# A change to a kernel

A Trainium2 kernel in raw Bass. Each change is traced through the code before it is run; then its result is given, and at the end why.

## The inputs

From the reference program:

~~~python
kernel_name = 'mk_cond_resid_d2_seqx_r2_c74ad0'
~~~

The reference program's inputs, by name, type and shape:

~~~text
x: float32 [16, 512, 512]
itok_B_0_8: int32 [16]
itok_B_0_7: int32 [16]
L0_cond_W1: float32 [10, 512, 128]
L0_cond_b1: float32 [10, 128]
L0_cond_W2: float32 [10, 128, 512]
L0_cond_b2: float32 [10, 512]
L0_cond_gamma: float32 [10, 512]
L0_cond_beta: float32 [10, 512]
L1_cond_W1: float32 [512, 2048]
L1_cond_b1: float32 [2048]
L1_cond_W2: float32 [2048, 384]
L1_cond_b2: float32 [384]
L1_cond_We: float32 [8, 2048, 128]
L1_cond_be: float32 [8, 128]
~~~

## The kernel

This version passes the check below. Parts that the changes do not touch are left out, as marked.

~~~python
import numpy as np
import concourse.bass as bass
from concourse import mybir
P = 128
class Pair:
    def __init__(self, index):
        self.index = index
    def batch(self, b):
        return self.index * 2 + b
    def count(self, per_pair, extra):
        return self.index * per_pair + extra
    def front(self, per_pair, extra):
        return (self.index - 1) * per_pair + extra
def build(nc, xT, x, lang, expert, a_w1, a_b1, a_w2, a_b2, a_gamma, a_beta,
# ... lines 15 to 18 left out
    BATCHES, TOK, D = x.shape
    HID = m_b1.shape[0] * m_b1.shape[1]
    SHARED, PART = m_w2.shape[1], m_we.shape[-1]
    LANGS, EXPERTS = a_w1.shape[0], m_we.shape[0]
    PAIRS = BATCHES // 2
    KC = D // P
    TT = TOK // P
    HC = HID // P
    GROUPS = HC // 2
    WIDE = PART + SHARED + PART
# ... lines 29 to 56 left out
    aw = sb("aw", [P, 2, 2, D], f32r)
    aw_raw = sb("aw_raw", [P, 2, 2, D], f32, "aw")
# ... lines 59 to 63 left out
    x1 = sb("x1", [P, 2, TT, D])
    resid = sb("resid", [P, 2, TT, D])
    xs = sb("xs", [P, TT, D])
    vecs = sb("vecs", [P, 3, D])
    m_bias = sb("m_bias", [P, 2, D])
# ... lines 69 to 86 left out
    w2_kept = nc.dram_tensor("w2_kept", [GROUPS, P, 2, 2, SHARED], f32r, kind="Internal").ap()
    x1_turned = nc.dram_tensor("x1_turned", [PAIRS, 2, TT, KC, P, P], f32, kind="Internal").ap()
    up_a, up_b, up_c = (nc.alloc_psum_tensor(f"up_{n}", [P, TOK], f32) for n in "abc")
    down = [nc.alloc_psum_tensor(f"down{t}", [P, D], f32) for t in range(TT)]
# ... lines 91 to 101 left out
    in_b1, in_vec, in_gamma, in_mb = (sems(n, 2) for n in ("in_b1_", "in_vec", "in_gamma", "in_mb"))
# ... lines 103 to 118 left out
    dve_xlo, dve_h0lo, b_low, dve_t = (sem(n) for n in ("dve_xlo", "dve_h0lo", "b_low", "dve_t"))
    pool_var = sem("pool_var")
    dve_u, dve_st, dve_mv, dve_var, dve_gm, dve_x1 = (
        sem(n) for n in ("dve_u", "dve_st", "dve_mv", "dve_var", "dve_gm", "dve_x1"))
    dve_out = sems("dve_out", 2)
    dve_w1, dve_w2 = sem("dve_w1"), sem("dve_w2")
    pool_c, pool_ident, aw_rounded, aw_split = sem("pool_c"), sem("pool_ident"), sem("aw_rounded"), sem("aw_split")
    pool_xb, pool_rstd, pool_res = sem("pool_xb"), sem("pool_rstd"), sem("pool_res")
# ... lines 127 to 135 left out
    pairs = [Pair(n) for n in range(PAIRS)]
    first, last_pair = pairs[0], pairs[-1]
# ... lines 138 to 145 left out
    def b21_raw(c):
        return resid[:, 0, c, :]
# ... lines 148 to 159 left out
    def vec_tile(m, b, n):
        return resid[:, 1, n, :] if m is first and b == 1 else vecs[:, n, :]
    B2, GAMMA, BETA = range(3)
    def before(i):
        return pairs[i.index - 1]
# ... lines 165 to 169 left out
    def group_done(eng, pr, b, k):
        if k % 2 == 0:
            eng.wait_ge(pe_h[b], pr.count(GROUPS // 2, k // 2 + 1))
        else:
            eng.wait_ge(pe_y[b], pr.count(2 * GROUPS, TT * (k // 2 + 1)))
    def slots_free(eng, i, b, k):
        if k >= 2:
            group_done(eng, i, b, k - 2)
        elif i is not first:
# ... lines 179 to 182 left out
    FIRST_BANKS = down, (up_b, up_c, aux, down[0])
    FIRST_B11, FIRST_B21 = (down[3], down[1]), (down[2], down[1])
    FIRST_B12, FIRST_B22 = (down[3], up_b), (aux, down[0])
    FIRST_C = up_a, down[2], down[1], up_c
    WARMING = 12, 2, 0, 0
    def three_passes(eng, bank, a_hi, a_lo, b_hi, b_lo, opens, closes):
        eng.matmul(bank, a_hi, b_hi, start=opens, stop=False, skip_group_check=True)
        eng.matmul(bank, a_hi, b_lo, start=False, stop=False, skip_group_check=True)
        return eng.matmul(bank, a_lo, b_hi, start=False, stop=closes, skip_group_check=True)
# ... lines 192 to 247 left out
    def pe_p1(eng, i, m, k):
        if i is pairs[1] and k == 0:
            eng.wait_ge(pool_w1, 3)
        elif i is not first:
# ... lines 252 to 261 left out
    def pe_p5(eng, i, m, k):
# ... lines 263 to 265 left out
        if i is pairs[1] and k == 0:
# ... lines 267 to 296 left out
    def tile_columns(pr, b, k, h, part, t):
        return g[:, b, k % 2, h, part, t * P:(t + 1) * P]
    def pe_down(eng, pr, b, k, halves=range(2)):
        opens, closes = k % 2 == 0, k % 2 == 1
        if pr is first:
            eng.wait_ge(dve_w2, k + 1)
        else:
            eng.wait_ge(dve_w2, GROUPS)
            eng.wait_ge(in_w2[k % 2], pr.count(8 * GROUPS, 16 * (k // 2 + 1)))
        eng.wait_ge(pool_e[b], pr.count(GROUPS, k + 1))
        cols = slice(b * PART, b * PART + D)
        for h in halves:
            eng.wait_ge(dve_glo[b], pr.count(2 * GROUPS, 2 * k + h + 1))
            for t in range(TT):
                if opens and h == 0:
                    if b == 1:
                        eng.wait_ge(dve_out[0], pr.count(4 * GROUPS, 2 * TT * (k // 2) + 2 * (t + 1)))
                    elif pr is first and k == 0:
                        eng.wait_ge(act_gelu, 4)
                        eng.wait_ge(act_b12, 2)
                        eng.wait_ge(dve_t, 6)
                    else:
                        eng.wait_ge(dve_out[1], pr.count(2 * GROUPS, TT * (k // 2 - 1) + t + 1))
                last = three_passes(eng, down[t][:, :], tile_columns(pr, b, k, h, HI, t), tile_columns(pr, b, k, h, LO, t),
# ... lines 321 to 326 left out
    def pe_adapter_up(eng, m, b, k, bank=aux):
        if k == 0:
            eng.wait_ge(aw_split, m.front(4, 2 * b + 1))
            if b == 0 and m is pairs[1]:
                eng.wait_ge(dve_t, 5)
# ... lines 332 to 357 left out
    def pe_first_x_part(eng, b, t, k):
# ... lines 359 to 367 left out
        if b == 1 and k == 0 and t == 3:
            eng.wait_ge(dve_x1, 1)
# ... lines 370 to 390 left out
    def pe_transpose(eng, m, b, c, bank=aux):
        for t in range(TT):
            last = eng.transpose(bank[:, t * P:(t + 1) * P], x1[:, b, t, c * P:(c + 1) * P], ident[:, :])
        last.then_inc(pe_tr[b], 1)
    def pe_first_transpose(eng, of, c, bank):
        for t in range(TT):
            col = (of == B21) * 2 * P + c * P
            last = eng.matmul(bank[:, t * P:(t + 1) * P], x1[:, 0, t, col:col + P], ident[:, :], is_transpose=True,
# ... lines 399 to 407 left out
    def pe_first_b12(eng, t):
        eng.wait_ge(dve_x1, TT + t + 1)
        for c in range(2):
            last = eng.matmul(FIRST_B12[c][:, t * P:(t + 1) * P], x1[:, 1, t, c * P:(c + 1) * P], ident[:, :],
# ... lines 412 to 435 left out
    def pe_step(eng, i, m, k):
# ... lines 437 to 443 left out
        if k % 2 == 0:
            if k >= 2:
                pe_down(eng, i, 0, k - 1)
            elif i is not first:
                pe_down(eng, before(i), 0, GROUPS - 1)
        else:
            if k >= 2:
                pe_down(eng, i, 1, k - 2)
            elif i is not first:
# ... lines 453 to 467 left out
        if k % 2 == 0:
            if k >= 2:
                pe_down(eng, i, 1, k - 2)
            elif i is not first:
                pe_down(eng, before(i), 1, GROUPS - 2)
        elif i is last_pair and k == GROUPS - 1:
# ... lines 474 to 491 left out
    def act_g(eng, i, k, tile):
# ... lines 493 to 495 left out
        elif tile == C11:
            eng.wait_ge(pe_p[2], seven(i, k + 1))
        elif tile == C12:
            eng.wait_ge(dve_c12, seven(i, k + 1))
        elif tile == C22:
# ... lines 501 to 507 left out
        eng.activation(values, source, ACT.Gelu, bias=m_b1_sb[:, j:j + 1]).then_inc(act_gelu, 1)
# ... lines 509 to 519 left out
    def act_relu(eng, m, b, bank=aux):
# ... lines 521 to 523 left out
        if m is not first:
            eng.wait_ge(pe_a2, m.count(2 * TT, b * TT))
            if b == 0:
                eng.wait_ge(dve_t, m.count(8, 0))
# ... lines 528 to 558 left out
    def act_first_b12_copy(eng, c, bank):
        eng.wait_ge(pe_tr[1], c + 1)
        eng.wait_ge(dve_t, c + 1)
# ... lines 562 to 573 left out
    def act_t_hi(eng, m, of, c):
        eng.wait_ge(dve_t, m.count(8, T_ORDER.index((of, c)) + 1))
# ... lines 576 to 583 left out
    def act_w2_hi(eng, k):
        eng.wait_ge(in_w2[k % 2], 16 * (k // 2 + 1))
        eng.copy(w2[:, k % 2, :, HI, PART:D], w2_raw[:, k % 2, :, LO, PART:D]).then_inc(act_w2hi, 1)
# ... lines 587 to 615 left out
    def act_step(eng, i, m, k):
# ... lines 617 to 620 left out
            return
        if k > 0:
            act_g(eng, i, k - 1, C21)
        elif i is not first:
            act_g(eng, before(i), GROUPS - 1, C21)
        if i is not first and k < GROUPS - 1 and (k > 0 or before(i) is not first):
            load_w1(eng, i, k + 1)
        act_seed_b(eng, i, k)
        if k > 0:
            act_keep_p5(eng, i, k)
        if k == 1:
            act_keep_u2(eng, i, k)
        if i is first and k % 2 == 1:
            act_w2_hi(eng, k - 1)
        if k == 0 and before(i) is first:
            act_next_blocks(eng, i)
        if k == 0 and i is not first:
            if before(i) is not first:
                for c in range(2):
                    act_t_hi(eng, i, T3, c)
            for c in range(2):
                act_block_hi(eng, i, B22, c)
            if before(i) is first:
                load_w1(eng, i, k + 1)
                for c in range(2):
                    act_t_hi(eng, i, T3, c)
            act_keep_p5(eng, i, k)
            if m:
                act_aw_hi(eng, m, 0, 0)
            act_keep_u2(eng, i, k)
            for c in range(2):
                act_t_hi(eng, i, T4, c)
        if m:
            if k in (2, 4):
                act_relu(eng, m, k // 2 - 1)
            if k in (1, 2, 3):
                b, c = ADAPTER_UP[k]
                act_xT_hi(eng, m, b, c)
                act_xT_hi(eng, m, b, c + 1)
            if k > 0 and k in ADAPTER_WEIGHTS:
                act_aw_hi(eng, m, *ADAPTER_WEIGHTS[k])
            if k == GROUPS - 1:
                for c in range(2):
                    act_block_hi(eng, m, B11, c)
                if i is not first:
                    load_w1(eng, m, 0)
        if k > 1:
            act_keep_u2(eng, i, k)
        if i is first and k == GROUPS - 1:
            act_w1_hi(eng, k + 1)
        act_g(eng, i, k, C11)
        if i is first and k < GROUPS - 1:
            act_w1_hi(eng, k + 1)
        if m and k == GROUPS - 1:
            for c in range(2):
                act_t_hi(eng, m, T1, c)
        if m and k == 0:
            act_xT_hi(eng, m, 0, 0)
            act_xT_hi(eng, m, 0, 1)
        act_g(eng, i, k, C12)
        if i is first and k == GROUPS - 1:
            act_w2_hi(eng, k)
        act_g(eng, i, k, C22)
        if i is first and k in (3, 5):
            act_w2_hi(eng, k)
        if m and k == GROUPS - 1 and i is not first:
            act_next_blocks(eng, m)
    def dve_sum_c12(eng, i, k):
        eng.wait_ge(pe_p[3], seven(i, k + 1))
        eng.wait_ge(act_u2, seven(i, k + 1))
        eng.tensor_tensor(u2[:, :], up_c[:, :], u2[:, :], ALU.add).then_inc(dve_c12, 1)
    def dve_sum_c22(eng, i, k):
        eng.wait_ge(pe_p[7], seven(i, k + 1))
        eng.wait_ge(act_p5, seven(i, k + 1))
        eng.tensor_tensor(q[:, :], up_b[:, :], q[:, :], ALU.add).then_inc(dve_c22, 1)
    def dve_g_lo(eng, i, k, tile):
        b, h = ((0, 0), (1, 0), (1, 1), (0, 1))[tile]
        eng.wait_ge(act_ghi[b], i.count(2 * GROUPS, 2 * k + h + 1))
        eng.tensor_tensor(g[:, b, k % 2, h, LO, :], g_raw[:, b, k % 2, h, LO, :],
                          raw(g[:, b, k % 2, h, HI, :]), ALU.subtract).then_inc(dve_glo[b], 1)
# ... lines 701 to 723 stand in the diff
        eng.wait_ge(act_xhi, m.front(2 * KC, b * KC + k + 1))
        eng.tensor_tensor(tile[:, LO, :], values[:, LO, :], raw(tile[:, HI, :]), ALU.subtract).then_inc(dve_xlo, 1)
    def dve_h0_lo(eng, m, b):
        tile, values = h0_tile(m, b)
        eng.wait_ge(act_h0hi, m.front(2, b + 1))
        eng.tensor_tensor(tile[:, LO, :], values[:, LO, :], raw(tile[:, HI, :]), ALU.subtract).then_inc(dve_h0lo, 1)
    def dve_add_adapter(eng, m, b, t, bank):
        n = b * TT + t + 1
        eng.wait_ge(pe_a2, m.count(2 * TT, n))
        eng.wait_ge(pool_xb, m.front(4 * TT, 2 * n))
        eng.tensor_tensor(x1[:, b, t, :], bank[:, :], x1[:, b, t, :], ALU.add).then_inc(dve_u, 1)
    def dve_moments(eng, m, b, t):
        n = b * TT + t + 1
        eng.wait_ge(dve_u, m.front(2 * TT, n))
        eng.bn_stats(stats[:, :], x1[:, b, t, :]).then_inc(dve_st, 1)
        eng.wait_ge(dve_st, m.count(2 * TT, n))
        eng.memset(spare[:, :], 0.0)
        eng.bn_aggr(mean_var[:, b, t, :], stats[:, :]).then_inc(dve_mv, 1)
        eng.wait_ge(dve_mv, m.count(2 * TT, n))
        eng.tensor_scalar(var_eps[:, n - 1:n], mean_var[:, b, t, 1:2], EPS, None, ALU.add).then_inc(dve_var, 1)
        if t == 0:
            eng.wait_ge(in_gamma[b], m.count(16, 16))
        eng.scalar_tensor_tensor(out=x1[:, b, t, :], in0=x1[:, b, t, :], scalar=mean_var[:, b, t, 0:1],
                                 in1=vec_tile(m, b, GAMMA), op0=ALU.subtract, op1=ALU.mult).then_inc(dve_gm, 1)
    def dve_b2_lo(eng):
        low = slice(LOW_ROW, B2_ROWS)
        eng.wait_ge(pool_b2hi, 1)
        eng.tensor_tensor(b2_row[low, HI, :], b2_row_raw[low, LO, :], raw(b2_row[low, HI, :]),
                          ALU.subtract).then_inc(dve_b2lo, 1)
    def dve_first_x_beta(eng, t):
        eng.wait_ge(pe_x, t + 1)
        if t == 0:
            eng.wait_ge(in_vec[0], 16)
        eng.tensor_tensor(x1[:, 0, t, :], FIRST_BANKS[0][t][:, :], vec_tile(first, 0, BETA),
                          ALU.add).then_inc(dve_first_beta, 1)
    def dve_first_moments(eng, b, t, bank):
        n = b * TT + t + 1
        eng.wait_ge(pe_a2, n)
        eng.bn_stats(stats[:, :], bank[:, :]).then_inc(dve_st, 1)
        eng.wait_ge(dve_st, n)
        eng.memset(spare[:, :], 0.0)
        eng.bn_aggr(mean_var[:, b, t, :], stats[:, :]).then_inc(dve_mv, 1)
        eng.wait_ge(dve_mv, n)
        if t == 0:
            eng.wait_ge(in_gamma[b], 16)
        eng.scalar_tensor_tensor(out=bank[:, :], in0=bank[:, :], scalar=mean_var[:, b, t, 0:1],
                                 in1=vec_tile(first, b, GAMMA), op0=ALU.subtract, op1=ALU.mult).then_inc(dve_gm, 1)
    def dve_first_finish(eng, b, t, bank):
        n = b * TT + t + 1
        if b == 0:
            eng.wait_ge(dve_first_beta, t + 1)
        else:
            eng.wait_ge(pool_first_beta, t + 1)
        eng.wait_ge(pool_rstd, n)
        eng.wait_ge(dve_gm, n)
        eng.scalar_tensor_tensor(out=x1[:, b, t, :], in0=bank[:, :], scalar=rstd[:, n - 1:n],
                                 in1=x1[:, b, t, :], op0=ALU.mult, op1=ALU.add).then_inc(dve_x1, 1)
    def dve_finish(eng, m, b, t):
        n = b * TT + t + 1
        eng.wait_ge(pool_rstd, m.count(2 * TT, n))
        eng.wait_ge(dve_gm, m.count(2 * TT, n))
        eng.scalar_tensor_tensor(out=x1[:, b, t, :], in0=x1[:, b, t, :], scalar=rstd[:, n - 1:n],
                                 in1=xs[:, t, :], op0=ALU.mult, op1=ALU.add).then_inc(dve_x1, 1)
    def dve_finishes(eng, m, k):
        if m and k - 1 in ADAPTER_DOWN:
            b, t = ADAPTER_DOWN[k - 1]
            dve_finish(eng, m, b, t)
            dve_finish(eng, m, b, t + 1)
    def dve_turn(eng, m, b, t):
        n = b * TT + t + 1
        eng.wait_ge(dve_x1, m.count(2 * TT, n))
        if b == 0 and t == 0:
            eng.wait_ge(pe_a1, m.count(2 * KC, 2 * KC))
        if b == 1 and t % 2 == 0:
            eng.wait_ge(kept_turned[0][t // 2], m.front(16 * Q, 16 * Q))
        eng.transpose(turned[:, t, :, :], x1[:, b, t, :].rearrange("p (j r) -> p j r", r=B32)).then_inc(dve_turned, 1)
    def dve_turns(eng, m, b, t):
        dve_turn(eng, m, b, t)
        dve_turn(eng, m, b, t + 1)
    def dve_b_lo(eng, m, of, c, bank=None):
# ... lines 804 to 807 left out
    def dve_t1(eng, m, c):
        block_landed(eng, m, B12, c)
        eng.wait_ge(b_low, b_count(m, B11, c))
        eng.tensor_tensor(t1[:, c, :], b12[:, c, :], t1[:, c, :], ALU.subtract).then_inc(dve_t, 1)
# ... lines 812 to 815 left out
    def dve_first_t1(eng, c):
        eng.wait_ge(act_kept, c + 1)
        eng.wait_ge(act_first_b12, c + 1)
        eng.tensor_tensor(t1[:, c, :], FIRST_B12[c][:, :], t1[:, c, :], ALU.subtract).then_inc(dve_t, 1)
    def dve_first_t4(eng, c):
        eng.wait_ge(pe_first, 4)
        eng.wait_ge(act_kept, 2 + c + 1)
        eng.wait_ge(dve_t, T_ORDER.index((T2, c)) + 1)
        eng.tensor_tensor(bo_raw[:, T4, c, LO, :], b21_raw(c), t2_raw(c), ALU.subtract).then_inc(dve_t, 1)
# ... lines 825 to 828 left out
    def dve_t3(eng, m, c, bank=None):
# ... lines 830 to 836 left out
        eng.tensor_tensor(bo_raw[:, T3, c, LO, :], source, b12[:, c, :], ALU.subtract).then_inc(dve_t, 1)
    def dve_t2(eng, m, c, bank=None):
# ... lines 839 to 843 left out
        eng.wait_ge(dve_t, m.count(8, c + 1))
        source = block_raw(B22, c) if bank is None else bank[:, :]
        eng.tensor_tensor(t2_raw(c), source, t1[:, c, :], ALU.subtract).then_inc(dve_t, 1)
    def dve_t4(eng, m, c):
        block_landed(eng, m, B21, c)
        eng.wait_ge(pe_p[4], seven(m, 0))
        eng.wait_ge(dve_t, m.count(8, T_ORDER.index((T2, c)) + 1))
        eng.tensor_tensor(bo_raw[:, T4, c, LO, :], block_raw(B21, c), t2_raw(c), ALU.subtract).then_inc(dve_t, 1)
    def dve_weight_sums(eng, k):
        w, n = w1_raw[:, k % 2, LO], 0
        eng.wait_ge(in_w1raw[k % 2], 48 * (k // 2 + 1))
        eng.tensor_tensor(w[:, S1, :], a21[:, k % 2, :], w[:, A22, :], ALU.add).then_inc(dve_s, 1)
# ... lines 856 to 864 left out
    def dve_w2_lo(eng, k):
        eng.wait_ge(act_w2hi, k + 1)
        eng.tensor_tensor(w2[:, k % 2, :, LO, PART:D], w2_raw[:, k % 2, :, LO, PART:D],
                          raw(w2[:, k % 2, :, HI, PART:D]), ALU.subtract).then_inc(dve_w2, 1)
# ... lines 869 to 997 left out
    def dve_step(eng, i, m, k):
        if i is first:
            if k == 1:
                dve_second_step(eng, i, m)
            elif k > 1:
# ... lines 1003 to 1006 left out
            dve_g_lo(eng, i, k - 1, C21)
        else:
            dve_g_lo(eng, before(i), GROUPS - 1, C21)
        if k == 0:
            dve_next_blocks(eng, i)
        if m and last:
            for c in range(2):
                dve_b_lo(eng, m, B11, c)
        if m:
            if k in (2, 4):
                dve_h0_lo(eng, m, k // 2 - 1)
            if k in (2, 3):
                b, c = ADAPTER_UP[k]
                dve_xT_lo(eng, m, b, c)
                dve_xT_lo(eng, m, b, c + 1)
        if k == 1 or k > 2:
            dve_g_lo(eng, i, k - 1, C12)
            dve_g_lo(eng, i, k - 1, C22)
        if k % 2 == 0:
            if k >= 2:
                dve_down_sum(eng, i, 0, k - 1)
        else:
            if k >= 2:
                dve_down_sum(eng, i, 1, k - 2)
            else:
                dve_down_sum(eng, before(i), 1, GROUPS - 1)
        if k == 2:
            dve_g_lo(eng, i, k - 1, C12)
            dve_g_lo(eng, i, k - 1, C22)
        if m and k == 5:
            dve_turns(eng, m, 0, 2)
            dve_finish(eng, m, *ADAPTER_DOWN[k - 1])
            dve_sum_c12(eng, i, k)
            b, t = ADAPTER_DOWN[k - 1]
            dve_finish(eng, m, b, t + 1)
        elif m and k == 4:
            dve_sum_c12(eng, i, k)
            dve_finishes(eng, m, k)
        else:
            dve_finishes(eng, m, k)
        if m and k in (5, 6):
            dve_turns(eng, m, 1, 2 * (k - 5))
        if m and k == 1:
            dve_xT_lo(eng, m, 0, 2)
            dve_xT_lo(eng, m, 0, 3)
        if m and last:
            for c in range(2):
                dve_t1(eng, m, c)
        if not (m and k in (4, 5)):
            dve_sum_c12(eng, i, k)
        dve_sum_c22(eng, i, k)
        dve_g_lo(eng, i, k, C11)
        if m and k == 0:
            dve_xT_lo(eng, m, 0, 0)
            dve_xT_lo(eng, m, 0, 1)
        if k == 0:
            dve_g_lo(eng, before(i), GROUPS - 1, C12)
            dve_g_lo(eng, before(i), GROUPS - 1, C22)
        if m and k in ADAPTER_DOWN:
            b, t = ADAPTER_DOWN[k]
            dve_add_adapter(eng, m, b, t, up_a)
            dve_add_adapter(eng, m, b, t + 1, up_c)
            dve_moments(eng, m, b, t)
            dve_moments(eng, m, b, t + 1)
        if m and k == 4:
            dve_turns(eng, m, 0, 0)
        if m and last:
            for c in range(2):
                dve_t2(eng, m, c)
            for c in range(2):
                dve_b_lo(eng, m, B21, c)
        if not m and last:
            dve_g_lo(eng, i, k, C12)
            dve_g_lo(eng, i, k, C22)
    def pool_aw_lo(eng, m, b, n):
        tile, values = aw_tile(m, b, n)
        eng.wait_ge(aw_rounded, m.front(4, 2 * b + n + 1))
        eng.tensor_tensor(tile[:, LO, :], values[:, LO, :], raw(tile[:, HI, :]), ALU.subtract).then_inc(aw_split, 1)
    def pool_biases(eng, m, b, t):
        n = 2 * (b * TT + t)
# ... lines 1087 to 1099 stand in the diff
    def pool_b2_hi(eng):
        eng.wait_ge(in_b2[0], 32)
        eng.tensor_tensor(b2_row[:, HI, :], b2_row_raw[:, LO, :], ones[0:B2_ROWS, 0, :].to_broadcast([B2_ROWS, TOK]),
                          ALU.mult).then_inc(pool_b2hi, 1)
    def pool_first_x_beta(eng, t):
        eng.wait_ge(in_first_x[t], 16)
        if t == 0:
            eng.wait_ge(in_vec[1], 16)
        eng.tensor_tensor(x1[:, 1, t, :], x1[:, 1, t, :], vec_tile(first, 1, BETA), ALU.add).then_inc(pool_first_beta, 1)
    def pool_first_w1_lo(eng, n):
        if n < 2:
            s = slice(n * A22, n * A22 + 2)
            eng.wait_ge(act_first_w, n + 1)
        else:
            s = slice(A11, A22) if n == 2 else slice(A22, S3 + 1)
            eng.wait_ge(act_w1hi, GROUPS)
        eng.tensor_tensor(w1[:, 0, LO, s, :], w1_raw[:, 0, LO, s, :], raw(w1[:, 0, HI, s, :]),
                          ALU.subtract).then_inc(pool_w1, 1)
    def pool_rsqrt(eng, m, b, t):
        n = b * TT + t + 1
        if m is first:
            eng.wait_ge(dve_mv, n)
            eng.tensor_scalar(var_eps[:, n - 1:n], mean_var[:, b, t, 1:2], EPS, None, ALU.add).then_inc(pool_var, 1)
            eng.wait_ge(pool_var, n)
        else:
            eng.wait_ge(dve_var, m.front(2 * TT, n))
        eng.tensor_tensor(rstd[:, n - 1:n], var_eps[:, n - 1:n], minus_half[:, :], ALU.pow).then_inc(pool_rstd, 1)
    def pool_residual(eng, i, b, t):
        eng.wait_ge(dve_x1, i.count(2 * TT, 2 * TT))
        eng.wait_ge(in_mb[b], i.count(16, 32))
# ... lines 1130 to 1140 stand in the diff
        cols = slice(0, PART) if b == 0 else slice(D, WIDE)
        return w2[:, k % 2, :, HI, cols], w2[:, k % 2, :, LO, cols], w2_raw[:, k % 2, :, LO, cols]
    def pool_expert(eng, i, b, k):
        hi, lo, values = expert_tiles(b, k)
        eng.wait_ge(in_e[b][k % 2], i.count(8 * GROUPS, 16 * (k // 2 + 1)))
        if expert_hi_made_by_act(i, b, k):
            eng.wait_ge(act_eh[b], k + b)
        else:
            by_act = 0 if i is first and k == 0 else b + 1
            eng.tensor_copy(hi, values).then_inc(pool_eh[b], 1)
            eng.wait_ge(pool_eh[b], i.count(GROUPS, k + 1) - by_act)
        eng.tensor_tensor(lo, values, raw(hi), ALU.subtract).then_inc(pool_e[b], 1)
    def pool_t_lo(eng, m, of, c):
        eng.wait_ge(act_thi, m.count(8, T_ORDER.index((of, c)) + 1))
        eng.tensor_tensor(bo[:, of, c, LO, :], t_values(of, c), raw(bo[:, of, c, HI, :]),
                          ALU.subtract).then_inc(t_low[of], 1)
    def pool_weight_sums(eng, k):
        w, n = w1_raw[:, k % 2, LO], 4 * max(0, k - 2)
        eng.wait_ge(in_w1raw[k % 2], 48 * (k // 2 + 1))
        eng.tensor_tensor(w[:, S1, :], a21[:, k % 2, :], w[:, A22, :], ALU.add).then_inc(pool_s, 1)
        eng.tensor_tensor(w[:, S3, :], w[:, A11, :], a21[:, k % 2, :], ALU.subtract).then_inc(pool_s, 1)
        eng.wait_ge(pool_s, n + 1)
        eng.tensor_tensor(w[:, S2, :], w[:, S1, :], w[:, A11, :], ALU.subtract).then_inc(pool_s, 1)
        eng.wait_ge(pool_s, n + 3)
        eng.tensor_tensor(w[:, S4, :], w[:, A12, :], w[:, S2, :], ALU.subtract).then_inc(pool_s, 1)
    def pool_roots(eng, m, k):
        if k - 1 in ADAPTER_DOWN:
            b, t = ADAPTER_DOWN[k - 1]
            pool_rsqrt(eng, m, b, t)
            pool_rsqrt(eng, m, b, t + 1)
    def pool_first_step(eng, i, m, k):
        if k == 0:
            for c in range(2):
                pool_t_lo(eng, i, T1, c)
            return
        if k == 1:
# ... lines 1177 to 1191 stand in the diff
            pool_expert(eng, i, 0, 2)
# ... lines 1193 to 1199 stand in the diff
        if k % 2 == 1:
            pool_expert(eng, i, 0, k - 1)
            pool_expert(eng, i, 1, k - 1)
        else:
            pool_expert(eng, i, 1, k - 1)
        if k == 5:
            pool_biases(eng, m, 1, 2)
            pool_biases(eng, m, 1, 3)
        if k == 4:
            eng.wait_ge(aw_split, m.front(4, 3))
            pool_aw_lo(eng, m, 1, 1)
# ... lines 1211 to 1217 stand in the diff
            pool_expert(eng, i, 0, k)
            pool_expert(eng, i, 1, k)
        elif k % 2 == 1:
            pool_expert(eng, i, 0, k)
    def pool_step(eng, i, m, k):
        if i is first:
            pool_first_step(eng, i, m, k)
            return
        if k == 0:
            if before(i) is not first:
                pool_t_lo(eng, i, T3, 0)
                pool_t_lo(eng, i, T3, 1)
            pool_t_lo(eng, i, T4, 0)
            pool_t_lo(eng, i, T4, 1)
            if m:
                pool_aw_lo(eng, m, 0, 0)
        if m:
            pool_roots(eng, m, k)
        if k % 2 == 1:
            pool_expert(eng, i, 0, k - 1)
            pool_expert(eng, i, 1, k - 1)
        elif k > 0:
            pool_expert(eng, i, 1, k - 1)
        if m and k == 2:
            pool_aw_lo(eng, m, 1, 0)
        if k in (1, 2):
            for t in range(TT):
                pool_residual(eng, i, k - 1, t)
        if m:
            if k == 1:
                pool_aw_lo(eng, m, 0, 1)
                pool_expert(eng, i, 0, 1)
            if k in (1, 2):
                pool_biases(eng, m, 0, 2 * (k - 1))
                pool_biases(eng, m, 0, 2 * (k - 1) + 1)
            if k == 4:
                pool_aw_lo(eng, m, 1, 1)
            if k in (4, 5):
                pool_biases(eng, m, 1, 2 * (k - 4))
                pool_biases(eng, m, 1, 2 * (k - 4) + 1)
            if k == GROUPS - 1:
                for of, c in T_ORDER[:2]:
                    pool_t_lo(eng, m, of, c)
        if k % 2 == 1 and not (m and k == 1):
            pool_expert(eng, i, 0, k)
        if k == GROUPS - 1:
            pool_expert(eng, i, 1, k)
            if m:
                for of, c in T_ORDER[2:4]:
                    pool_t_lo(eng, m, of, c)
    def load_xT(eng, m, b, k):
        if m is not first:
            eng.wait_ge(pe_a1, m.count(2 * KC, b * KC + k // 2 * 2))
            if b == 0 and k < 2 and m is not pairs[1]:
                eng.wait_ge(b_low, m.count(6, 0))
                eng.wait_ge(dve_t, m.count(8, 0))
        eng.dma_start(xT_tile(m, b, k)[1][:, LO, :], xT[m.batch(b), k, :, :]).then_inc(in_xT[b][k], 16)
    def load_aw(eng, m, b, n, language):
        if m is not first:
            if n == 0:
                eng.wait_ge(pe_a1, m.count(2 * KC, b * KC))
            else:
                eng.wait_ge(pe_a2, m.count(2 * TT, b * TT))
        src = a_w1 if n == 0 else a_w2
        eng.dma_start(aw_tile(m, b, n)[1][:, LO, :], src[language, :, :]).then_inc(in_aw[b][n], 16)
    def load_first_aw(eng, language):
        halves = slice(0, D // 2), slice(D // 2, D)
        for s, landed in zip(halves, (in_aw[0][0], in_first_aw)):
            eng.dma_start(aw_tile(first, 0, 0)[1][:, LO, s], a_w1[language, :, s]).then_inc(landed, 16)
    def load_b1(eng, m, b, language):
        if m is not first:
            eng.wait_ge(act_h0, m.count(2, b - 1))
        eng.dma_start(a_b1_sb[:, b:b + 1], a_b1[language, :, :]).then_inc(in_b1[b], 16)
    def load_biases(eng, m, b, language):
        if m is pairs[1] and b == 0:
            eng.wait_ge(dve_first_beta, TT)
        elif m is not first:
            eng.wait_ge(pool_xb, m.front(4 * TT, 2 * b * TT))
        for n, src in ((B2, a_b2), (BETA, a_beta)):
            eng.dma_start(vec_tile(m, b, n), src[language, :, :].to_broadcast([P, D])).then_inc(in_vec[b], 16)
# ... lines 1298 to 1304 left out
    def load_first_x(eng):
        for t in range(TT):
            eng.dma_start(x1[:, 1, t, :], x[1, t * P:(t + 1) * P, :]).then_inc(in_first_x[t], 16)
    def load_first_beta(eng, b, language):
        eng.dma_start(vec_tile(first, b, BETA), a_beta[language, :, :].to_broadcast([P, D])).then_inc(in_vec[b], 16)
    def load_gamma(eng, m, b, language):
        if m is not first:
            eng.wait_ge(dve_gm, m.count(2 * TT, b * TT))
        eng.dma_start(vec_tile(m, b, GAMMA), a_gamma[language, :, :].to_broadcast([P, D])).then_inc(in_gamma[b], 16)
    def load_x(eng, m, b, ts=range(TT)):
        for t in ts:
            if m is not first:
                eng.wait_ge(dve_x1, m.count(2 * TT, (b - 1) * TT + t + 1))
            eng.dma_start(xs[:, t, :], x[m.batch(b), t * P:(t + 1) * P, :]).then_inc(in_x[b][t], 16)
    def load_expert_bias(eng, m, b, expert_id):
        eng.wait_ge(pool_res, m.count(2 * TT, 0))
        eng.dma_start(m_bias[:, b, SHARED:D], m_be[expert_id, :, :].to_broadcast([P, PART])).then_inc(in_mb[b], 16)
# ... lines 1322 to 1345 left out
    def load_w2_raw(eng, k):
# ... lines 1347 to 1350 left out
        eng.dma_start(w2_raw[:, k % 2, :, LO, PART:D], m_w2_groups[k, :, :, :]).then_inc(in_w2[k % 2], 16)
    def keep_w2(eng, k):
        eng.wait_ge(dve_w2, k + 1)
        eng.dma_start(raw(w2_kept[k, :, :, :, :]), raw(w2[:, k % 2, :, :, PART:D])).then_inc(kept_w2[k % 2], 16)
    def load_w2(eng, i, k):
# ... lines 1356 to 1358 left out
        eng.dma_start(raw(w2[:, k % 2, :, :, PART:D]), raw(w2_kept[k, :, :, :, :])).then_inc(in_w2[k % 2], 16)
    def load_experts(eng, k, experts):
        for b in range(2):
            cols = slice(0, PART) if b == 0 else slice(D, WIDE)
# ... lines 1363 to 1366 left out
        eng.wait_ge(dve_turned, m.front(2 * TT, b * TT + 2 * half + 2))
        blocks = x1_turned[m.index, b, ts].rearrange("t c (j i) (q e) -> q i (t c j) e", j=Q, q=Q)
        for q in range(Q):
            source = turned[q * B32:(q + 1) * B32, ts].rearrange("p t j e -> p (t j) e")
            eng.dma_start(blocks[q], source).then_inc(kept_turned[b][half], 16)
    def wait_kept(eng, m, b):
        for half in range(2):
            eng.wait_ge(kept_turned[b][half], m.front(16 * Q, 16 * Q))
    def load_blocks(eng, m, of):
        b, k = TURNED[of]
        wait_kept(eng, m, b)
        if of == B12:
            eng.wait_ge(dve_t, m.count(8, 0))
        elif of == B11:
            eng.wait_ge(dve_t, m.count(8, 0))
            eng.wait_ge(t_low[T1], m.count(2, 0))
        else:
            wait_kept(eng, m, 1 - b)
        for c in range(2):
            block = block_raw(of, c).rearrange("p (t n) -> p t n", t=TT)
            source = x1_turned[m.index, b, :, k + c].rearrange("t p n -> p t n")
            eng.dma_start(block, source).then_inc(in_turned[b][k + c], 16)
    def store(eng, i, b):
        for t in range(TT):
            if b == 0:
                eng.wait_ge(dve_out[0], i.count(4 * GROUPS, 3 * GROUPS + 2 * (t + 1)))
            else:
                eng.wait_ge(dve_out[1], i.count(2 * GROUPS, 3 * GROUPS // 2 + t + 1))
            eng.dma_start(out[i.batch(b), t * P:(t + 1) * P, :], resid[:, b, t, :]).then_inc(out_done[b][t], 16)
    def language_of(eng, m, b):
        return eng.value_load(lang[0:1, m.batch(b):m.batch(b) + 1], min_val=0, max_val=LANGS - 1)
    def expert_ids(eng, i):
        return [eng.value_load(expert[0:1, i.batch(b):i.batch(b) + 1], min_val=0, max_val=EXPERTS - 1) for b in range(2)]
    def sp_early(eng, m, language):
        load_xT(eng, m, 0, 0)
        load_xT(eng, m, 0, 1)
        load_aw(eng, m, 0, 0, language)
    def sp_pair(eng, i, m, after, ids):
        experts, language_a = ids
        for k in range(GROUPS):
            if i is first:
                if k == 0:
                    eng.wait_ge(pe_a1, 2 * KC)
                    eng.wait_ge(pe_a2, 2 * TT)
                    sp_early(eng, m, language_a)
                else:
                    if k == 4:
                        load_aw(eng, m, 1, 1, language_b)
                    load_w1_raw(eng, k + 1)
                    if k == 5:
                        first_w2(eng, k, experts)
                        keep_turned(eng, m, 0, 0)
                        keep_turned(eng, m, 0, 1)
                    if k == 1:
                        load_xT_pair(eng, m, 0, 2)
                    if k < GROUPS - 1:
                        keep_w1(eng, k)
                if k == 1 or k % 2 == 0 and k > 0:
                    keep_w2(eng, k - 1)
            elif m:
                if k == 1:
                    load_xT_pair(eng, m, 0, 2)
                if k == 5:
                    keep_turned(eng, m, 0, 0)
                    keep_turned(eng, m, 0, 1)
            if m and k == 6:
                load_blocks(eng, m, B11)
                keep_turned(eng, m, 1, 0)
            if i is first and k == 3:
                first_w2(eng, k, experts)
            if m:
                if k == 0:
                    load_aw(eng, m, 0, 1, language_a)
                    load_b1(eng, m, 0, language_a)
                    load_biases(eng, m, 0, language_a)
                    load_x(eng, m, 0)
                    load_gamma(eng, m, 0, language_a)
                    if i is first:
                        language_b = language_of(eng, m, 1)
                if k == 3:
# ... lines 1447 to 1453 stand in the diff
                    if i is not first:
                        load_aw(eng, m, 1, 1, language_b)
                    load_gamma(eng, m, 1, language_b)
                    load_x(eng, m, 1, (2, 3))
            if i is not first and k == 0:
                load_xT_pair(eng, m, 0, 0)
                store(eng, before(i), 0)
                if m:
                    language_b = language_of(eng, m, 1)
            if m and k == 2:
                load_xT_pair(eng, m, 1, 2)
            if m and i is not first and k == 6:
                keep_turned(eng, m, 1, 1)
                load_blocks(eng, m, B12)
            if k % 2 == 0 and (i is not first or k > 0):
                if i is first:
                    load_w2_raw(eng, k)
                else:
                    load_w2(eng, i, k)
                load_experts(eng, k, experts)
            if i is first and k == 6:
                keep_turned(eng, m, 1, 1)
            if m and k == GROUPS - 1:
                if i is first:
                    load_blocks(eng, m, B12)
                    load_w2_raw(eng, k)
                    load_experts(eng, k, experts)
                load_blocks(eng, m, B22)
                load_blocks(eng, m, B21)
            if i is first:
                if k == GROUPS - 1:
                    keep_w2(eng, k - 1)
                    keep_w1(eng, k)
            elif k % 2 == 1:
                load_w2(eng, i, k)
                load_experts(eng, k, experts)
            if i is not first and k == 1:
                store(eng, before(i), 1)
            if m and k == 1:
                load_xT_pair(eng, m, 1, 0)
                load_aw(eng, m, 1, 0, language_b)
            if m and k == 2:
                next_experts = expert_ids(eng, m)
                next_language = language_of(eng, after, 0) if after else None
            if after and k == GROUPS - 1:
                load_aw(eng, after, 0, 0, next_language)
        if i is first:
            keep_w2(eng, GROUPS - 1)
            keep_w1(eng, GROUPS)
        return (next_experts, next_language) if m else None
    def first_w2(eng, k, experts):
        keep_w2(eng, k - 1)
        load_w2_raw(eng, k)
        load_experts(eng, k, experts)
    def load_xT_pair(eng, m, b, k):
        if m:
            load_xT(eng, m, b, k)
            load_xT(eng, m, b, k + 1)
    def run(eng, step):
        for n, i in enumerate(pairs):
            for k in range(GROUPS):
                step(eng, i, pairs[n + 1] if n + 1 < PAIRS else None, k)
    with nc.Block() as block:
        @block.sync
        def _(eng):
            language = language_of(eng, first, 0)
            load_first_aw(eng, language)
            load_first_beta(eng, 0, language)
            load_first_b2(eng, language)
            load_b1(eng, first, 0, language)
            load_aw(eng, first, 0, 1, language)
            load_gamma(eng, first, 0, language)
            for k in range(KC):
                load_xT(eng, first, 1, k)
            load_w1_raw(eng, 0)
            eng.dma_start(m_b1_sb[:, :], m_b1).then_inc(in_const, 16)
            load_w1_raw(eng, 1)
            load_first_x(eng)
            load_w2_raw(eng, 0)
            experts = expert_ids(eng, first)
# ... lines 1534 to 1536 left out
            for b in range(2):
                eng.dma_start(m_bias[:, b, 0:SHARED], m_b2.to_broadcast([P, SHARED])).then_inc(in_mb[b], 16)
                load_expert_bias(eng, first, b, experts[b])
            ids = experts, language_of(eng, pairs[1], 0)
            for n, i in enumerate(pairs):
                ids = sp_pair(eng, i, pairs[n + 1] if n + 1 < PAIRS else None,
                              pairs[n + 2] if n + 2 < PAIRS else None, ids)
# ... lines 1544 to 1549 left out
        def _(eng):
# ... lines 1551 to 1566 left out
            eng.wait_ge(dve_x1, TT)
# ... lines 1568 to 1608 left out
        def _(eng):
# ... lines 1610 to 1654 left out
            act_xT_hi(eng, pairs[1], 0, 0)
            act_seed_b(eng, first, 1)
            act_aw_hi(eng, pairs[1], 0, 0)
            act_xT_hi(eng, pairs[1], 0, 1)
# ... lines 1659 to 1663 left out
        def _(eng):
# ... lines 1665 to 1690 left out
            dve_xT_lo(eng, pairs[1], 0, 0)
            dve_aw_lo(eng, pairs[1], 0, 0)
            dve_xT_lo(eng, pairs[1], 0, 1)
# ... lines 1694 to 1727 left out
def kernel(x, itok_B_0_8, itok_B_0_7, L0_cond_W1, L0_cond_b1, L0_cond_W2, L0_cond_b2,
# ... lines 1729 to 1732 left out
    B, S, D = x.shape
    L, _, A = L0_cond_W1.shape
    HID = L1_cond_W1.shape[1]
    E, _, PART = L1_cond_We.shape
    KC, HC = D // P, HID // P
    c = np.ascontiguousarray
    arrays = {
# ... lines 1740 to 1746 left out
        "a_b2": c(np.asarray(L0_cond_b2).reshape(L, 1, D)),
        "a_gamma": c(np.asarray(L0_cond_gamma).reshape(L, 1, D)),
        "a_beta": c(np.asarray(L0_cond_beta).reshape(L, 1, D)),
# ... lines 1750 to 1752 left out
        "m_b2": c(np.asarray(L1_cond_b2).reshape(1, D - PART)),
        "m_we": c(np.asarray(L1_cond_We).reshape(E, HC // 2, 2, P, PART).transpose(0, 1, 3, 2, 4)),
        "m_be": c(np.asarray(L1_cond_be).reshape(E, 1, PART)),
# ... lines 1756 to 1759 left out
    out = nc.dram_tensor("out", (B, S, D), mybir.dt.float32, kind="ExternalOutput").ap()
    build(nc, *args, out)
    return run_bass_kernel_spmd(nc, [arrays], core_ids=[0]).results[0]["out"]
~~~

## The check

Each version is built for the chip and then run in the instruction-level simulator with its race detector on. The run must end, and the outputs must be finite and agree with the reference within bounds. A version can fail by a data race, a semaphore race, a deadlock, NaN or inf, wrong values, a read of memory that it has not written, or a refusal by the build. The simulator fills memory that was never written with NaN and refuses most reads of bytes that still belong to an earlier tile.

## Change 1, to the kernel above

~~~diff
--- before.py
+++ after.py
@@ -701,23 +701,19 @@
     def dve_down_sum(eng, pr, b, k):
         for t in range(TT):
             eng.wait_ge(pe_y[b], pr.count(2 * GROUPS, TT * (k // 2) + t + 1))
-            before_sum = resid
-            if pr is first and k == 1:
-                eng.wait_ge(dve_x1, b * TT + t + 1)
-                before_sum = x1
-            elif k == (3 if pr is first else 1):
+            if k == 1:
                 eng.wait_ge(pool_res, pr.count(2 * TT, b * TT + t + 1))
             if b == 0:
                 if k > 1:
                     eng.wait_ge(dve_out[0], pr.count(4 * GROUPS, 2 * TT * (k // 2 - 1) + 2 * (t + 1)))
-                eng.tensor_tensor(resid[:, 0, t, SHARED:D], down[t][:, 0:PART], before_sum[:, 0, t, SHARED:D],
+                eng.tensor_tensor(resid[:, 0, t, SHARED:D], down[t][:, 0:PART], resid[:, 0, t, SHARED:D],
                                   ALU.add).then_inc(dve_out[0], 1)
-                eng.tensor_tensor(resid[:, 0, t, 0:SHARED], down[t][:, PART:D], before_sum[:, 0, t, 0:SHARED],
+                eng.tensor_tensor(resid[:, 0, t, 0:SHARED], down[t][:, PART:D], resid[:, 0, t, 0:SHARED],
                                   ALU.add).then_inc(dve_out[0], 1)
             else:
                 if k > 1:
                     eng.wait_ge(dve_out[1], pr.count(2 * GROUPS, TT * (k // 2 - 1) + t + 1))
-                eng.tensor_tensor(resid[:, 1, t, :], down[t][:, :], before_sum[:, 1, t, :],
+                eng.tensor_tensor(resid[:, 1, t, :], down[t][:, :], resid[:, 1, t, :],
                                   ALU.add).then_inc(dve_out[1], 1)
     def dve_xT_lo(eng, m, b, k):
         tile, values = xT_tile(m, b, k)
@@ -1087,13 +1083,11 @@
         eng.wait_ge(in_x[b][t], m.front(16, 16))
         if t == 0:
             eng.wait_ge(in_vec[b], 16 + m.front(32, 32))
+            eng.wait_ge(pool_res, m.count(2 * TT, (b - 1) * TT))
             if m is pairs[1]:
                 eng.wait_ge(pe_tr[b], KC)
             else:
-                eng.wait_ge(pool_res, m.count(2 * TT, (b - 1) * TT))
                 eng.wait_ge(dve_turned, m.front(2 * TT, 0))
-        if m is pairs[1]:
-            eng.wait_ge(dve_out[b], (2 - b) * (t + 1))
         eng.tensor_tensor(x1[:, b, t, :], xs[:, t, :], vec_tile(m, b, B2), ALU.add).then_inc(pool_xb, 1)
         eng.wait_ge(pool_xb, m.front(4 * TT, n + 1))
         eng.tensor_tensor(xs[:, t, :], xs[:, t, :], vec_tile(m, b, BETA), ALU.add).then_inc(pool_xb, 1)
@@ -1130,11 +1124,6 @@
         if i is not first:
             eng.wait_ge(out_done[b][t], i.count(16, 0))
         eng.tensor_tensor(resid[:, b, t, :], x1[:, b, t, :], m_bias[:, b, :], ALU.add).then_inc(pool_res, 1)
-    def pool_first_bias(eng, b):
-        for t in range(TT):
-            eng.wait_ge(in_mb[b], 32)
-            eng.wait_ge(dve_out[b], (2 - b) * (t + 1))
-            eng.tensor_tensor(resid[:, b, t, :], resid[:, b, t, :], m_bias[:, b, :], ALU.add).then_inc(pool_res, 1)
     def expert_hi_made_by_act(i, b, k):
         return i is first and (1 - b) <= k <= 1
     def expert_tiles(b, k):
@@ -1177,15 +1166,19 @@
             pool_expert(eng, i, 0, 1)
             eng.wait_ge(aw_split, m.front(4, 1))
             pool_aw_lo(eng, m, 0, 1)
+            for t in range(TT):
+                pool_residual(eng, i, 0, t)
+            pool_biases(eng, m, 0, 0)
             pool_expert(eng, i, 1, 0)
             pool_weight_sums(eng, 3)
+            pool_biases(eng, m, 0, 1)
             return
         if k == 2:
-            pool_biases(eng, m, 0, 0)
-            pool_biases(eng, m, 0, 1)
             pool_expert(eng, i, 1, 1)
             pool_biases(eng, m, 0, 2)
             pool_biases(eng, m, 0, 3)
+            for t in range(TT):
+                pool_residual(eng, i, 1, t)
             return
         pool_roots(eng, m, k)
         if k == 3:
@@ -1193,7 +1186,6 @@
             pool_weight_sums(eng, 4)
             pool_expert(eng, i, 1, 2)
             pool_expert(eng, i, 0, 3)
-            pool_first_bias(eng, 0)
             return
         if k == 4:
             pool_biases(eng, m, 1, 0)
@@ -1211,7 +1203,6 @@
         pool_weight_sums(eng, k + 1)
         if k == 4:
             pool_biases(eng, m, 1, 1)
-            pool_first_bias(eng, 1)
         if k == GROUPS - 1:
             pool_first_w1_lo(eng, 2)
             pool_first_w1_lo(eng, 3)
@@ -1447,7 +1438,6 @@
                     load_b1(eng, m, 1, language_b)
                     load_biases(eng, m, 1, language_b)
                     load_x(eng, m, 1, (0, 1))
-                if k == (6 if i is first else 3):
                     for b in range(2):
                         load_expert_bias(eng, m, b, next_experts[b])
                 if k == 4:
~~~

### Trace

1. The hunks in order.
- `dve_down_sum`: the `x1` source is gone. Every pair reads `resid`, and the `pool_res` wait sits at k = 1.
- `pool_biases`: the `pool_res` wait becomes general, and the per-t `dve_out[b]` wait for `pairs[1]` goes. It touches `x1`, `xs`, `pool_xb`.
- `pool_first_bias` is deleted.
- `pool_first_step` k = 1 and k = 2: `pool_residual(i, 0, t)` and biases (0,0), (0,1) move into k = 1; `pool_residual(i, 1, t)` goes at the end of k = 2.
- k = 3 and k = 4: the calls of `pool_first_bias` go.
- `sp_pair`: `load_expert_bias` for the next pair moves from k = 6 to k = 3 when `i is first`.

2. Sum arithmetic. The four `down` banks and `t == 3` give TT = 4, and the `[P, D]` transposed slices agree with KC = 4. Before, first-pair sum k = 1 wrote `down + x1`, and the bias was added later. Now Pool writes `resid = x1 + m_bias` and the sum adds `down`. Is the bias counted once? Yes: `pool_first_bias` has no caller left, and each (b, t) gets one `pool_residual`. For k = 3, `if k > 1` waits for `dve_out`, and `resid` holds the k = 1 sum. Only the float order changes.

3. `pool_res` values. The first pair increments it 4 times at Pool k = 1 and 4 times at k = 2, so 8 in all, as the removed calls did. `dve_down_sum(first, 0, 1)` waits for t+1, that is 1..4; b = 1 waits for 5..8. For `pairs[1]`, `count(8, b*4+t+1)` gives 9..16. Only Pool increments it, in queue order, so each wait names specific residuals.

4. Who supplies the operands of the new `pool_residual(first, ...)`? It waits `dve_x1 >= 8`, which covers all eight `x1` tiles, and `in_mb[b] >= 32`, which covers the two preamble loads into `m_bias`. The `load_expert_bias` call for `first` waits for `pool_res >= 0`. All operands are SBUF, legal for Pool; the Trainium skill bars Pool only from PSUM.

5. Does the early write to `resid[:, 1, t, :]` destroy `vec_tile(first, 1, n)`, which is `resid[:, 1, n, :]`? GAMMA is read in `dve_first_moments`, which increments `dve_gm`. `dve_first_finish` waits `dve_gm >= n` before raising `dve_x1`. BETA is read by `pool_first_x_beta`, and `dve_first_finish` for b = 1 waits `pool_first_beta >= t + 1`. So `dve_x1 >= 8` stands behind both sets of readers. B2 of the first pair goes through `b2_row` for b = 0, as printed, and through `b2_column` for b = 1.

6. Does the early write to `resid[:, 0, 0..1, :]` destroy `b21_raw(c)`? This one is serious: `dve_first_t4` reads it, and T4 needs t2, which needs t1, which needs B12, transposed only after `dve_x1 >= TT + t + 1`. So `dve_x1 >= 8` alone does not cover these reads, and the old write after `pe_y` did.

7. What else stands before the Pool write at k = 1? `pool_aw_lo(eng, m, 0, 1)` waits `aw_rounded >= front(4, 2) = 2`. That second rounding is `act_aw_hi(m, 0, 1)`; the (0, 0) one is in the printed ACT preamble, and the other printed call that the first pair can reach is in `act_step` under `k > 0 and k in ADAPTER_WEIGHTS`. The table itself is left out, but any such call follows `act_g(eng, i, k - 1, C21)`, at the earliest `act_g(first, 0, C21)`.

8. Does that reach the b21 readers? If C21 of k = 0 is activated from a product with T4, as the left-out lines may have it, that product must exist first, and T4's high half comes from `act_t_hi`, which waits `dve_t` 7 or 8. `dve_first_t4` is what raises those counts, so its reads would then be complete. The high and low halves of B21 feed products for C11, activated earlier on ACT. The Trainium skill gives ScalarE and VectorE strict FIFO queues, but this chain would run over semaphores: `dve_t`, the product's count, then `aw_rounded`. The first-step ordering itself is in lines left out; the printed dependencies put the readers first.

9. `x1` overwritten sooner. `pool_biases(pairs[1], 0, 0)` now runs at k = 1 and writes `x1[:, 0, 0, :]`. Former readers: the PE transposes, covered by `pe_tr[0] >= KC`; `dve_down_sum`, which reads `x1` no longer; and `pool_residual`, covered by `pool_res >= count(8, -4) = 4`. All four residuals of b = 0 precede it, so t = 1, 2, 3 need no separate wait. For b = 1 the wait is 8, and biases (1, 0) come at k = 4, after the residuals at the end of k = 2. So removing the `dve_out` wait leaves no printed reader uncovered. What `pe_tr[0]` counts in the first transposes is partly left out, but it was the wait for these very PE readers.

10. Can Pool k = 1 hang? Biases (0, 0) need `in_x[0][0] >= 16` and `in_vec[0] >= 48`. SP issues these at k = 0 through `load_biases` (after `dve_first_beta >= 4`) and `load_x` (after `dve_x1 >= 5..8`). `load_b1` there waits `act_h0 >= 1`. Nothing in SP k = 0 waits for Pool k = 1. `pool_weight_sums(3)` still needs the SP k = 2 load, issued before that step's `load_xT_pair`, and nothing printed in SP k = 1 or 2 needs a residual.

11. DVE against Pool. DVE k = 2 runs `dve_down_sum(first, 0, 1)`, which needs residuals 1..4. Pool's route there needs `act_eh[0]`, `aw_split >= 1` from the DVE preamble, and `aw_rounded >= 2` from ACT. In the non-first schedule Pool splits (0, 1) at k = 1, which fits an ACT rounding at k = 1, ahead of DVE k = 2. DVE k = 3 needs 5..8. Pool k = 2 reaches them after `pool_expert(1, 1)` and biases (0, 2), (0, 3), whose inputs were loaded earlier. No cycle shows.

12. `load_expert_bias` at SP k = 3 waits `pool_res >= count(8, 0) = 8`. Can this stall SP for ever? The eight residuals finish with Pool k = 2, which needs SP loads only up to k = 2. Before, a step later than k = 3 was required because the last `pool_first_bias` fell at Pool k = 4; that reason is gone. `next_experts` is bound at k = 2. The overwrite of `m_bias[:, b, SHARED:D]` follows the eight reads, and `pairs[1]` waits `in_mb >= count(16, 32) = 48`.

13. Weighing. No count disagrees, no operand is illegal, and no buffer grows. The riskiest new access is Pool's write of `resid[:, 0, 0..1, :]` over `b21_raw`. The line that closes it is `eng.wait_ge(aw_rounded, m.front(4, 2 * b + n + 1))`, placed before it in the queue and behind ACT's C21 of k = 0. The remaining risk is an alias or order in the omitted lines. The forecast is a pass.

Verdict before the run: it passes the check (chance of passing: 83 in 100).

### Result

The version failed with a data race.

~~~text
RaceCondition: Single-core race (core 0)
WRITE(resid_69) without proper synchronization with prior op READ(resid_69) which is DVE instruction #71, but this WRITE is only synchronized with DVE instructions through #60.
Prior Instruction I-13434 : DVE TensorTensor wait:S[dve_t]>=3 out=[dt.float32@bo_raw_54_set+6656:[[14336, 128], [1, 512]]] in=[dt.float32@resid_69_set:[[4096, 128], [1, 512]], dt.float32@h0_raw_63_set:[[1024, 128], [1, 512]]] op=AluOpType.subtract  update:S[dve_t]++1
Current Instruction I-16699 :  PL TensorTensor wait:S[in_mb0]>=32 out=[dt.float32@resid_69_set:[[4096, 128], [1, 512]]] in=[dt.float32@x1_68_set:[[4096, 128], [1, 512]], dt.float32@m_bias_72_set:[[1024, 128], [1, 512]]] op=AluOpType.add  update:S[pool_res]++1
~~~

## Trying a fix

The reader is `dve_first_t4(eng, 0)`, DVE instruction #71: its own wait is `dve_t >= 3`, and `b21_raw(0)` is `resid[:, 0, 0, :]`, offset 0 of the 4096-element row. The writer is `pool_residual(first, 0, 0)`, with the wait `in_mb0 >= 32`, which is ordered only behind DVE #60. Step 6 named this overlap, but the `aw_rounded` chain of steps 7 and 8 does not reach #71. The change set it off by moving the residuals to Pool k = 1 without a wait for this reader. `dve_first_t4(eng, 1)` has the same slip on `resid[:, 0, 1, :]`. The repair needs completion of both reads. The eight T blocks each raise `dve_t` once, so 8 covers both whatever `T_ORDER` is. One wait before t = 0 serves every later Pool write.

~~~diff
--- before.py
+++ after.py
@@ -1124,4 +1124,6 @@
         if i is not first:
             eng.wait_ge(out_done[b][t], i.count(16, 0))
+        elif b == 0 and t == 0:
+            eng.wait_ge(dve_t, 8)
         eng.tensor_tensor(resid[:, b, t, :], x1[:, b, t, :], m_bias[:, b, :], ALU.add).then_inc(pool_res, 1)
     def expert_hi_made_by_act(i, b, k):
~~~

`dve_t >= 8` puts both `b21_raw` reads before Pool's first write, and queue order carries that to the b = 1 residuals. A hang is unlikely: the T blocks feed the k = 1 products, while the first sum that needs a residual comes at DVE k = 2. The next `dve_t` increments belong to `pairs[1]` and follow on the same engine. The remaining risk is another reader of `resid` or `x1` in left-out lines, or an order there that this race hid. Chance of passing: 80 in 100.

The patched version passed the check.

The run confirms that `dve_t` >= 8 before Pool's first residual closes the race and does not hang; the patched version was not run on a chip. It cures the fault and keeps the change whole. `pool_expert(eng, i, 1, 0)` and `pool_weight_sums(eng, 3)` queue behind the wait too. The forecast's placing of T blocks among the k = 1 products, and of the first sum at DVE k = 2, leans on left-out lines.

## Why change 1 failed

When the writer runs on another engine than a reader of the old contents, a semaphore wait, or a chain of them, must order the overwrite behind that read. Eight finishes in `dve_x1` do not imply T4. The rule is in the code and the message; the Trainium skill's overview adds that engines order only by semaphores and that unsynchronized access to one memory is a real hazard. Before the change DVE wrote these slots itself in `dve_down_sum`, and Pool followed behind `dve_out[b]`. A chip run that let Pool go first would form T4 from the residual.

The trace in hindsight. Steps 7 and 8 closed the overlap of step 6 wrongly through `aw_rounded`. It was assumed that C21 of k = 0 is formed with T4, while `dve_first_t4` itself waits `pe_first >= 4`, that is, for the k = 0 products; and that the second `act_aw_hi` comes "at the earliest" after `act_g(first, 0, C21)`, although the `ADAPTER_WEIGHTS` table and other ACT lines were out of view.

Printed code spoke against that certainty: `act_step` has an early `return` before its `act_g` call, and the ACT preamble already runs `act_seed_b(eng, first, 1)`, work of step 1. Where the second rounding really sits stays unseen. Step 8 also contradicts itself, placing the order in omitted lines and yet in "printed dependencies". What stood in print was that `pool_residual` names no `dve_t` wait while `dve_first_t4` signals only through `dve_t`.

Step 13 names the wrong closing line. The sums in steps 3, 10 and 12 recount correctly, and the patched version keeps those waits.

To carry over. When a write to an aliased buffer moves to another engine or earlier, find, for every reader of the old contents on another engine, a wait that its completion must precede, either directly or through a chain of waits that the code shows. Do not accept a chain through a third engine whose queue order is not printed.
